# A change to a kernel

A Trainium2 kernel in Tile for eight cores. Each change is traced through the code before it is run; then its result is given, and at the end why.

## The inputs

From the reference program:

~~~python
kernel_name = 'mk_prb_d1_jaxref_r8_bf320b'
_drawn_inputs = setup_float32
def setup_float32(seed: int=0):
    np.random.seed(seed)
    _w = jnp.asarray
    def _L0_attn_setup():
        import jax, jax.numpy as jnp
        import numpy as np
        B, S, D, H = (2, 256, 256, 16)
        HD = D // H
        NEG = jnp.float32(-1000000000.0)
        key = jax.random.key(0)
        ks = jax.random.split(key, 6)
        slopes = np.array([2 ** (-8.0 * (i + 1) / H) for i in range(H)], dtype=np.float32)
        return {'hidden_states': jax.random.normal(ks[0], (B, S, D), jnp.float32), 'qkv_w': jax.random.normal(ks[1], (3 * D, D), jnp.float32) * (1.0 / np.sqrt(D)), 'qkv_b': jax.random.normal(ks[2], (3 * D,), jnp.float32) * 0.01, 'out_w': jax.random.normal(ks[3], (D, D), jnp.float32) * (1.0 / np.sqrt(D)), 'out_b': jax.random.normal(ks[4], (D,), jnp.float32) * 0.01, 'alibi_slopes': jnp.asarray(slopes)}
    _L0_attn_in = _L0_attn_setup()
    def _L0_ffn_setup():
        import jax, jax.numpy as jnp
        import numpy as np
        B, S, H = (1, 128, 256)
        F = 128
        E = 16
        K = 2
        NS = 1
        ROUTE_SCALE = 1.0
        key = jax.random.key(0)
        ks = jax.random.split(key, 8)
        def w(k, shape, fan_in):
            return jax.random.normal(k, shape, jnp.float32) * fan_in ** (-0.5)
        return {'hidden_states': jax.random.normal(ks[0], (B, S, H), jnp.float32), 'gate_w': w(ks[1], (H, E), H), 'expert_bias': jnp.zeros((E,), jnp.float32), 'shared_gate_w': w(ks[2], (H, F * NS), H), 'shared_up_w': w(ks[3], (H, F * NS), H), 'shared_down_w': w(ks[4], (F * NS, H), F * NS), 'experts_gate_up': w(ks[5], (E, H, 2 * F), H), 'experts_down': w(ks[6], (E, F, H), F)}
    _L0_ffn_in = _L0_ffn_setup()
    _d = {'L0_attn_hidden_states': _L0_attn_in['hidden_states'], 'L0_attn_qkv_w': _L0_attn_in['qkv_w'], 'L0_attn_qkv_b': _L0_attn_in['qkv_b'], 'L0_attn_out_w': _L0_attn_in['out_w'], 'L0_attn_out_b': _L0_attn_in['out_b'], 'L0_attn_alibi_slopes': _L0_attn_in['alibi_slopes'], 'L0_ffn_gate_w': _L0_ffn_in['gate_w'], 'L0_ffn_expert_bias': _L0_ffn_in['expert_bias'], 'L0_ffn_shared_gate_w': _L0_ffn_in['shared_gate_w'], 'L0_ffn_shared_up_w': _L0_ffn_in['shared_up_w'], 'L0_ffn_shared_down_w': _L0_ffn_in['shared_down_w'], 'L0_ffn_experts_gate_up': _L0_ffn_in['experts_gate_up'], 'L0_ffn_experts_down': _L0_ffn_in['experts_down']}
    _x0 = _d['L0_attn_hidden_states']
    _d['L0_attn_hidden_states'] = jax.random.normal(jax.random.fold_in(jax.random.key(0), 1), (2, 1024, 256), dtype=_x0.dtype)
    del _x0
    return _d
def setup_float32(seed=0):
    import zlib
    import numpy as np
    out = dict(_drawn_inputs(seed))
    spreads = {'L0_ffn_expert_bias': (0.0, 0.1)}
    factors = {'L0_attn_qkv_b': 5.958, 'L0_attn_out_b': 7.617}
    for name, (base, spread) in spreads.items():
        noise = np.random.default_rng([zlib.crc32(name.encode()), seed]).standard_normal(out[name].shape)
        drawn = base * np.exp(spread * noise) if base else spread * noise
        out[name] = jnp.asarray(drawn.astype(out[name].dtype))
    for name, factor in factors.items():
        out[name] = (out[name] * factor).astype(out[name].dtype)
    return out
def setup_inputs():
    return {k: jnp.asarray(v).astype(jnp.bfloat16) for k, v in setup_float32(0).items()}
~~~

## The kernel

This version passes the check below.

~~~python
import numpy as np
import ml_dtypes
import concourse.bass as bass
from concourse import mybir
from concourse.replica_groups import (
    CoreAddress,
    get_dma_mask_from_physical,
    logical_to_physical_core_id,
)
BF = mybir.dt.bfloat16
F32 = mybir.dt.float32
U32 = mybir.dt.uint32
ALU = mybir.AluOpType
ACTF = mybir.ActivationFunctionType
ENG = mybir.EngineType
S, D, NE, FF = 1024, 256, 16, 128
BOUND_A = 0.4
XNORM2 = 257.0 * 1.02
HEADROOM = 72.0
DEN_MIN = 7e-33
GROUP = [list(range(8))]
def input_shard_spec():
    return {"L0_attn_hidden_states": ("core_a", None, None)}
def _tables():
    ident = np.eye(128, dtype=np.float32)
    k, q = np.mgrid[0:128, 0:128]
    mask = np.where(k > q, -1e30, 0.0).astype(np.float32)
    t = np.arange(S)
    pos = np.zeros((128, 2, S), np.float32)
    for g in range(4):
        pos[32 * g + 16, 1] = (t // 128) * 128
        pos[32 * g + 17, 1] = t % 128
        pos[32 * g + 18, 0] = -((t // 128) * 128)
        pos[32 * g + 19, 0] = -(t % 128)
    bf = ml_dtypes.bfloat16
    return np.concatenate([ident, mask], axis=1).astype(bf), pos.astype(bf)
class _Buf:
    def __init__(self, pool, make):
        self.pool, self.make, self.users, self.slot, self.t = pool, make, [], None, None
class _Task:
    pass
class Sched:
    COUNT = {"w": 2, "sc": 2, "av": 1}
    LAT = {"PE": 200, "ACT": 150, "DVE": 130, "POOL": 110, None: 0}
    def __init__(self):
        self.tasks = []
    def buf(self, pool, make):
        return _Buf(pool, make)
    def add(self, eng, dur, fn, deps, prio, at=0, acq=(), use=(), mode="f", after=()):
        t = _Task()
        t.alts = eng if isinstance(eng, dict) else {eng: dur}
        t.multi = isinstance(eng, dict)
        t.fn, t.deps, t.prio, t.at, t.acq, t.mode = fn, list(deps), prio, at, list(acq), mode
        t.after = list(after)
        t.start = t.end = t.eng = None
        t.coll = False
        t.idx = len(self.tasks)
        for b in list(acq) + list(use):
            b.users.append(t)
        self.tasks.append(t)
        return t
    def run(self, free, warm):
        slots = {p: [None] * n for p, n in self.COUNT.items()}
        free = dict(free)
        pemode = "f"
        todo = list(self.tasks)
        done = []
        def slot_time(pool, need):
            times = []
            for i, b in enumerate(slots[pool]):
                if b is None:
                    times.append((0, i))
                elif all(u.end is not None for u in b.users):
                    times.append((max(u.end + self.LAT[u.eng] for u in b.users), i))
            times.sort()
            return times[:need] if len(times) >= need else None
        while todo:
            cands = []
            for t in todo:
                if any(d.end is None for d in t.deps + t.after):
                    continue
                st = None
                base = t.at
                ok = True
                if t.acq:
                    st = slot_time(t.acq[0].pool, len(t.acq))
                    if st is None:
                        ok = False
                    else:
                        base = max(base, st[-1][0])
                if not ok:
                    continue
                best = None
                for e, d in t.alts.items():
                    r = base
                    for x in t.deps:
                        same = x.eng == e and e == "PE"
                        r = max(r, x.end + (0 if same else self.LAT[x.eng]))
                    s = max(r, free[e]) if e else r
                    if e == "PE" and t.mode != pemode:
                        d = d + 109
                    if best is None or s + d < best[0] + best[1]:
                        best = (s, d, e)
                cands.append((best, t, st))
            assert cands, [t.idx for t in todo]
            s0 = min(c[0][0] for c in cands)
            eng = next(c[0][2] for c in cands if c[0][0] == s0)
            pick = min((c for c in cands if c[0][2] == eng and c[0][0] <= s0 + (120 if eng else 0)), key=lambda c: (c[1].prio, c[1].idx))
            (s, d, e), t, st = pick
            t.start, t.end, t.eng = s, s + d, e
            if e:
                free[e] = s + d
            if e == "PE":
                pemode = t.mode
            if t.acq:
                for (_, i), b in zip(st, t.acq):
                    slots[b.pool][i] = b
                    b.slot = i
            todo.remove(t)
            done.append(t)
        self.order = sorted((t for t in done if t.fn), key=lambda t: (t.start, t.idx))
        cut = max(i for i, t in enumerate(self.order) if t.coll) + 1
        self.rest = self.order[cut:]
        self.order = self.order[:cut]
        first_down = min((t.start for t in done if getattr(t, "down", False)), default=10**9)
        pe_end = None
        for t in self.order:
            if t.eng == "PE":
                if pe_end is not None and t.start < first_down:
                    gap = t.start - pe_end
                    if gap > 420:
                        warm(int((gap - 130) // 290))
                pe_end = t.end
            self.emit(t)
    def finish(self):
        for t in self.rest:
            self.emit(t)
    def emit(self, t):
        for b in t.acq:
            b.t = b.make(f"{b.pool}{b.slot}")
        t.fn(t.eng) if t.multi else t.fn()
def kernel(tc, ins, outs):
    nc = tc.nc
    full = {k: v[tuple(slice(None) for _ in v.shape)] for k, v in ins.items()}
    x = full["L0_attn_hidden_states"][0]
    out = outs[0]
    qkv_w, qkv_b = full["L0_attn_qkv_w"], full["L0_attn_qkv_b"]
    out_w, out_b = full["L0_attn_out_w"], full["L0_attn_out_b"]
    slopes = full["L0_attn_alibi_slopes"]
    gate_w, ebias = full["L0_ffn_gate_w"], full["L0_ffn_expert_bias"]
    sg_w, su_w, sd_w = (full["L0_ffn_shared_gate_w"], full["L0_ffn_shared_up_w"], full["L0_ffn_shared_down_w"])
    e_gu, e_dn = full["L0_ffn_experts_gate_up"], full["L0_ffn_experts_down"]
    np_const, np_pos = _tables()
    d_const = nc.inline_tensor(np_const, name="tbl_const")
    d_pos = nc.inline_tensor(np_pos, name="tbl_pos")
    d_comb = nc.dram_tensor("comb_bounce", [2, NE, 128], BF)
    with (
        tc.sbuf_pool(name="cst", bufs=1) as cst,
        tc.sbuf_pool(name="wk", bufs=4) as wk,
        tc.sbuf_pool(name="wb", bufs=17) as wb,
        tc.sbuf_pool(name="sm", bufs=8) as sm,
        tc.psum_pool(name="pss", bufs=1) as pss,
        tc.psum_pool(name="psw", bufs=1) as psw,
        tc.psum_pool(name="psa", bufs=1) as psa,
    ):
        def T(shape, dt, name):
            return cst.tile(shape, dt, name=name)
        pid_p = nc.gpsimd.partition_id()
        ip = pid_p % 4
        junk = T([128, 512], BF, "junk")
        xt = T([128, 8, D], BF, "xt")
        wn = T([64, 3, D], BF, "wn")
        const = T([128, 256], BF, "const")
        pos = T([128, 2, S], BF, "pos")
        R = T([4, 2, 4, 32], BF, "R")
        slp = T([4, 4], BF, "slp")
        sla = T([128, 16], BF, "sla")
        vb = T([128, 64], BF, "vb")
        won = T([128, 2, D], BF, "won")
        gw = T([128, 2, NE], BF, "gw")
        eb = T([128, NE], BF, "eb")
        ob = T([128, D], BF, "ob")
        wgu = [T([128, 2, 2, D], BF, f"wgu{k}") for k in range(8)]
        wd = [T([128, 4, D], BF, f"wd{k}") for k in range(4)]
        wsh = T([128, 2, 2, FF], BF, "wsh")
        wsd = T([128, D], BF, "wsd")
        nc.vector.memset(junk[:], 0.0)
        nc.vector.memset(R[:], 0.0)
        xr = x.rearrange("(kb p) h -> p kb h", p=128)
        nc.sync.dma_start(out=xt[:, 0:2, :], in_=xr[:, 0:2, :])
        nc.scalar.dma_start(out=xt[:, 2:4, :], in_=xr[:, 2:4, :])
        nc.sync.dma_start(out=xt[:, 4:6, :], in_=xr[:, 4:6, :])
        nc.scalar.dma_start(out=const[:], in_=d_const[:, :])
        nc.scalar.dma_start(out=xt[:, 6:8, :], in_=xr[:, 6:8, :])
        nc.gpsimd.dma_start(
            out=wn[:],
            in_=qkv_w.rearrange("(s r o) h -> r o s h", s=3, r=4)[bass.ds(ip, 1)].rearrange("u o s h -> (u o) s h"),
        )
        nc.gpsimd.dma_start(
            out=vb[:],
            in_=qkv_b[512:768].rearrange("(r n) -> r n", r=4)[bass.ds(ip, 1)].broadcast_to([128, 64]),
        )
        nc.sync.dma_start(out=R[:, 0, :, 0:16], in_=qkv_b[0:256].rearrange("(hg g d) -> hg g d", g=4, d=16))
        nc.sync.dma_start(out=R[:, 1, :, 0:16], in_=qkv_b[256:512].rearrange("(hg g d) -> hg g d", g=4, d=16))
        nc.sync.dma_start(out=slp[:], in_=slopes[:].rearrange("(hg g) -> hg g", g=4))
        nc.sync.dma_start(out=pos[:, :, 0:512], in_=d_pos[:, :, 0:512])
        nc.sync.dma_start(out=pos[:, :, 512:1024], in_=d_pos[:, :, 512:1024])
        nc.sync.dma_start(out=sla[:], in_=slopes[:].rearrange("(o n) -> o n", o=1).broadcast_to([128, 16]))
        nc.sync.dma_start(out=gw[:], in_=gate_w.rearrange("(p c) e -> p c e", c=2))
        nc.sync.dma_start(out=eb[:], in_=ebias[:].rearrange("(o n) -> o n", o=1).broadcast_to([128, NE]))
        nc.sync.dma_start(out=ob[:], in_=out_b[:].rearrange("(o n) -> o n", o=1).broadcast_to([128, D]))
        nc.sync.dma_start(out=wsh[:, :, 0, :], in_=sg_w.rearrange("(p c) f -> p c f", c=2))
        nc.sync.dma_start(out=wsh[:, :, 1, :], in_=su_w.rearrange("(p c) f -> p c f", c=2))
        gur = e_gu.rearrange("e (p c) f -> p e c f", c=2)
        dnr = e_dn.rearrange("e p f -> p e f")
        for k in range(8):
            nc.sync.dma_start(out=wgu[k][:], in_=gur[:, 2 * k : 2 * k + 2, :, :])
            if k == 2:
                nc.sync.dma_start(out=won[:], in_=out_w.rearrange("(t p) h -> p t h", p=128))
                nc.sync.dma_start(out=wsd[:], in_=sd_w[:, :])
            if k >= 4:
                nc.sync.dma_start(out=wd[k - 4][:], in_=dnr[:, 4 * k - 16 : 4 * k - 12, :])
        ident = const[:, 0:128]
        mask = const[:, 128:256]
        wqk = T([128, 2, 2, 4, 32], BF, "wqk")
        wvT = T([128, 2, 64], BF, "wvT")
        va = T([128, 8, 4, 17], BF, "va")
        ones = T([128, 128], BF, "ones")
        iota = T([128, NE], F32, "iota")
        epst = T([128, 1], F32, "epst")
        junk_one = T([128, 272], BF, "junk_one")
        nc.vector.memset(junk_one[:], 1.0)
        snd = [T([128, 8, 64], BF, f"snd{t}") for t in range(2)]
        rcv = [T([128, 8, 64], BF, f"rcv{t}") for t in range(2)]
        mhalf = T([128, 8], F32, "mhalf")
        dume = T([128, 1], F32, "dume")
        gsb = T([16, 8, 16], BF, "gsb")
        gab = T([16, 4, 16], BF, "gab")
        gx = T([128, 1], F32, "gx")
        nsl = T([128, 16], F32, "nsl")
        nb = T([128, 1], F32, "nb")
        negc = T([128, 1], F32, "negc")
        flg = T([128, 2, 16], BF, "flg")
        flagi = T([1, 1], mybir.dt.int32, "flagi")
        fbk = T([128, 8, 64], BF, "fbk")
        ve = T([128, 8], F32, "ve")
        nc.vector.memset(wqk[:], 0.0)
        nc.vector.memset(va[:, :, :, 16:17], 1.0)
        nc.vector.memset(ones[:], 1.0)
        nc.vector.memset(mhalf[:], -0.5)
        nc.vector.memset(epst[:], 1e-5)
        nc.vector.memset(dume[:], 0.0)
        for t in range(2):
            nc.vector.memset(snd[t][:], 0.0)
        nc.gpsimd.iota(iota[:], pattern=[[1, NE]], base=0, channel_multiplier=0, allow_small_or_imprecise_dtypes=True)
        pid_v = nc.vector.partition_id()
        iv, bv = pid_v % 4, (pid_v // 4) * 4
        mv = T([128, 8, 2], F32, "mv")
        rs = T([128, 8], F32, "rs")
        xn = T([128, 8, D], BF, "xn")
        xnT = T([128, 2, S], BF, "xnT")
        QK = T([128, 2, S], BF, "QK")
        xq = T([128, 2, 2, 128], BF, "xq")
        xo = T([128, 2, D], BF, "xo")
        xob = T([128, 2, D], F32, "xob")
        coli = T([128, 2], F32, "coli")
        combB = T([128, 2, NE, 128], BF, "combB")
        woT = T([128, 2, D], BF, "woT")
        po = psa.tile([128, 2, 256], F32, name="po")
        resA = T([128, D], BF, "resA")
        gathA = T([128, 8, D], BF, "gathA")
        gath = T([128, 8, D], BF, "gath")
        lraw = T([128, 3, NE], F32, "lraw")
        xoT = T([128, 2, 256], BF, "xoT")
        cm = T([128, 2, NE], BF, "rcm")
        nm = T([128, 2], F32, "nm")
        hr = T([128, 2], F32, "hr")
        rsc = T([128, 2, NE], F32, "rsc")
        sb = T([128, 2, NE], F32, "rsb")
        m8 = T([128, 2, 8], F32, "m8")
        i8 = T([128, 2, 8], U32, "i8")
        f8 = T([128, 2, 2], F32, "f8")
        o0 = T([128, 2, NE], F32, "o0")
        o1 = T([128, 2, NE], F32, "o1")
        dn = T([128, 2], F32, "dn")
        cT = T([16, 2, 128], BF, "cT")
        sch = Sched()
        add = sch.add
        PE, ACT, DVE, POOL = "PE", "ACT", "DVE", "POOL"
        def slot(pool, shape, dt, name):
            return sch.buf(pool, lambda tag: pools[pool].tile(shape, dt, name=name, tag=tag))
        pools = {"w": psw, "sc": pss}
        def warm(n):
            for _ in range(n):
                nc.tensor.matmul(po[:].rearrange("p t f -> p (t f)"), junk[:, 0:128], junk[:], start=True, stop=True, skip_group_check=True)
        sts = {}
        def bn(k):
            def f():
                sts[k] = sm.tile([128, 6], F32, name="st", tag="st")
                nc.vector.bn_stats(sts[k][:], xt[:, k, :])
            return f
        xarr = [11137, 11137, 11500, 11500, 12050, 12050, 12700, 12700]
        bnt = [add(DVE, 335, bn(k), [], k, at=xarr[k]) for k in range(8)]
        agt = [add(DVE, 75, (lambda k=k: nc.vector.bn_aggr(mv[:, k, :], sts[k][:])), [bnt[k]], k + 1.5) for k in range(8)]
        sqA = add(ACT, 190, lambda: nc.scalar.activation(rs[:, 0:4], mv[:, 0:4, 1], ACTF.Sqrt, bias=epst[:]), agt[:4], 0)
        tab = add(ACT, 1377, lambda: nc.scalar.activation(dume[:], dume[:], ACTF.Exp), [sqA], 0)
        rcA = add(DVE, 94, lambda: nc.vector.reciprocal(rs[:, 0:4], rs[:, 0:4]), [sqA], 0)
        def rsB():
            nc.gpsimd.tensor_scalar(ve[:, 4:8], mv[:, 4:8, 1], 1e-5, None, ALU.add)
            nc.gpsimd.tensor_tensor(rs[:, 4:8], ve[:, 4:8], mhalf[:, 4:8], ALU.pow)
        rB = add(POOL, 1300, rsB, agt[4:], 0)
        rr = [rcA] * 4 + [rB] * 4
        apt = [
            add(DVE, 256, (lambda k=k: nc.vector.tensor_scalar(xn[:, k, :], xt[:, k, :], mv[:, k, 0:1], rs[:, k : k + 1], ALU.subtract, ALU.mult)), [rr[k]], 1 + k // 4 * 14)
            for k in range(8)
        ]
        bw = slot("w", [128, 2, 3, 64], BF, "pw")
        def wT():
            for c in range(2):
                for s in range(3):
                    nc.tensor.transpose(bw.t[:, c, s, :], wn[:, s, bass.ds(c, 128, step=2)], ident[0:64, 0:64])
        def wE():
            nc.scalar.mul(wqk[:, :, 0, :, 0:16], bw.t[:, :, 0, :].rearrange("p c (g d) -> p c g d", d=16), 0.25)
            nc.scalar.copy(wqk[:, :, 1, :, 0:16], bw.t[:, :, 1, :].rearrange("p c (g d) -> p c g d", d=16))
            nc.scalar.copy(wvT[:], bw.t[:, :, 2, :])
        wTt = add(PE, 285, wT, [], 0, at=13900, acq=[bw])
        wEt = add(ACT, 474, wE, [wTt], 0, use=[bw])
        def colp():
            nc.gpsimd.tensor_scalar(R[:, 0, :, 0:16], R[:, 0, :, 0:16], 0.25, None, ALU.mult)
            for r in (0, 1):
                nc.gpsimd.tensor_copy(R[:, 0, :, 16 + r], slp[:])
                nc.gpsimd.tensor_copy(R[:, 1, :, 18 + r], slp[:])
        cp = add(POOL, 836, colp, [], 0, at=13200)
        bc = slot("w", [128, 2, 4], BF, "pc")
        def colT():
            for r in range(2):
                nc.tensor.transpose(bc.t[:, r, :], R[:, r].rearrange("p g d -> p (g d)"), ident[0:4, 0:4])
        ct = add(PE, 120, colT, [cp], 5, acq=[bc])
        colt = add(DVE, 67, lambda: nc.vector.tensor_copy(coli[:], bc.t[:, :, bass.ds(iv, 1)].rearrange("p r o -> p (r o)")), [ct], 3, use=[bc])
        xT = {}
        for h in range(2):
            for c in range(2):
                bt_ = slot("w", [128, 512], BF, "pt")
                def tr(h=h, c=c, b=bt_):
                    for j in range(4):
                        nc.tensor.transpose(b.t[:, 128 * j : 128 * j + 128], xn[:, 4 * h + j, bass.ds(c, 128, step=2)], ident)
                def ev(eng, h=h, c=c, b=bt_):
                    (nc.vector.tensor_copy if eng == DVE else nc.scalar.copy)(xnT[:, c, 512 * h : 512 * h + 512], b.t[:])
                t0 = add(PE, 224, tr, apt[4 * h : 4 * h + 4], 2 + h * 14, acq=[bt_])
                xT[h, c] = add({DVE: 331, ACT: 478}, None, ev, [t0], 2 + h * 14, use=[bt_])
        bg_ = slot("w", [128, 3, 128], F32, "pgr")
        def g0():
            for sg in range(8):
                o = bg_.t[0:16, 0, 16 * sg : 16 * sg + 16]
                for c in range(2):
                    w = wqk[:, c, sg // 4, sg % 4, 0:16]
                    nc.tensor.matmul(o, w, w, start=(c == 0), stop=False)
                r = R[:, sg // 4, sg % 4, 0:16]
                nc.tensor.matmul(o, r, r, start=False, stop=True)
        def g2():
            for g in range(4):
                nc.tensor.matmul(bg_.t[0:16, 1, 16 * g : 16 * g + 16], gsb[:, g, :], gsb[:, 4 + g, :], start=True, stop=True)
        def g8():
            nc.vector.tensor_reduce(gx[:], bg_.t[:, 2, 0:64], mybir.AxisListType.X, ALU.max)
            nc.vector.scalar_tensor_tensor(negc[:], gx[:], -XNORM2 / (2 * BOUND_A), nb[:], ALU.mult, ALU.add)
        def gsl():
            nc.vector.tensor_scalar(nsl[:], sla[:], float(S - 1), 0.0, ALU.mult, ALU.min)
            nc.vector.tensor_reduce(nb[:], nsl[:], mybir.AxisListType.X, ALU.min)
            nc.vector.tensor_scalar(nb[:], nb[:], HEADROOM - XNORM2 * 0.5 * BOUND_A, None, ALU.add)
        gs = add(DVE, 330, gsl, [], 2.7, at=14500)
        c = add(PE, 700, g0, [wEt, cp], 1, acq=[bg_])
        c = add(ACT, 190, lambda: nc.scalar.copy(gsb[:].rearrange("p s i -> p (s i)"), bg_.t[0:16, 0, :]), [c], 1, use=[bg_])
        c = add(PE, 110, g2, [c], 1, use=[bg_])
        c = add(ACT, 190, lambda: nc.scalar.activation(gab[:].rearrange("p s i -> p (s i)"), bg_.t[0:16, 1, 0:64], ACTF.Abs), [c], 1, use=[bg_])
        c = add(PE, 70, lambda: nc.tensor.matmul(bg_.t[:, 2, 0:64], ones[0:16, :], gab[:].rearrange("p s i -> p (s i)"), start=True, stop=True), [c], 1, use=[bg_])
        shift = add(DVE, 330, g8, [c, gs], 2.7, use=[bg_])
        kt, qt, vt = {}, {}, {}
        for h in range(2):
            tok = slice(512 * h, 512 * h + 512)
            pr = 3 + 14 * h
            if h == 0:
                bk = slot("sc", [128, 2, 512], F32, "pk")
            else:
                bk = slot("w", [128, 512], F32, "pk")
            bq = slot("w", [128, 512], F32, "pq")
            bv_ = slot("w", [128, 4, 64], F32, "pv")
            def kview(bk=bk, h=h):
                return bk.t[:, 1, :] if h == 0 else bk.t[:]
            def kp(kview=kview, tok=tok):
                nc.tensor.matmul(kview(), ident, pos[:, 1, tok], start=True, stop=False)
            def km(kview=kview, tok=tok, h=h):
                for c in range(2):
                    nc.tensor.matmul(kview(), wqk[:, c, 1].rearrange("p g d -> p (g d)"), xnT[:, c, tok], start=(h == 1 and c == 0), stop=(c == 1))
            def ke(kview=kview, tok=tok, h=h):
                if h == 0:
                    nc.scalar.activation(QK[:, 1, tok], kview(), ACTF.Identity, bias=coli[:, 1:2])
                else:
                    nc.vector.scalar_tensor_tensor(QK[:, 1, tok], kview(), coli[:, 1:2], pos[:, 1, tok], ALU.add, ALU.add)
            def qm(bq=bq, tok=tok):
                for c in range(2):
                    nc.tensor.matmul(bq.t[:], wqk[:, c, 0].rearrange("p g d -> p (g d)"), xnT[:, c, tok], start=(c == 0), stop=(c == 1))
            def qe(bq=bq, tok=tok):
                nc.vector.scalar_tensor_tensor(QK[:, 0, tok], bq.t[:], coli[:, 0:1], pos[:, 0, tok], ALU.add, ALU.add)
            def vm(bv_=bv_, h=h):
                for j in range(4):
                    for c in range(2):
                        nc.tensor.matmul(bv_.t[:, j, :], xnT[:, c, 512 * h + 128 * j : 512 * h + 128 * j + 128], wvT[:, c, :], start=(c == 0), stop=(c == 1))
            def vec(bv_=bv_, h=h):
                nc.vector.tensor_add(
                    va[:, 4 * h : 4 * h + 4, :, 0:16],
                    bv_.t[:].rearrange("p k (g d) -> p k g d", d=16),
                    vb[:].rearrange("p (g d) -> p g d", d=16).unsqueeze(1).broadcast_to([128, 4, 4, 16]),
                )
            xs = [xT[h, 0], xT[h, 1]]
            if h == 0:
                k0 = add(PE, 263, kp, [], pr, at=15000, acq=[bk], after=[apt[3]])
                k1 = add(PE, 526, km, [k0, wEt] + xs, pr, use=[bk])
                kt[h] = add(ACT, 571, ke, [k1, colt], pr, use=[bk])
            else:
                k1 = add(PE, 526, km, [wEt] + xs, pr, acq=[bk])
                kt[h] = add(DVE, 663, ke, [k1, colt], pr, use=[bk])
            q1 = add(PE, 526, qm, xs + [wEt], pr + 0.1, acq=[bq])
            qt[h] = add(DVE, 663, qe, [q1, colt], pr, use=[bq], at=16500)
            v1 = add(PE, 280, vm, xs + [wEt], pr + 0.5, acq=[bv_])
            vt[h] = add(DVE, 335, vec, [v1], pr + 0.6, use=[bv_])
        oq = [
            add(DVE, 135, (lambda t=t: nc.vector.tensor_copy(xq[:, :, t, :], xnT[:, :, 512 * t : 512 * t + 512].rearrange("p c (i q) -> p c i q", i=4)[:, :, bass.ds(iv, 1), :].rearrange("p c o q -> p c (o q)"))),
                [xT[t, 0], xT[t, 1]], 3.5 + 14 * t)
            for t in range(2)
        ]
        ox = add(POOL, 550, lambda: nc.gpsimd.tensor_copy(xo[:], xt[:].rearrange("p (t i) h -> p t i h", t=2)[:, :, bass.ds(ip, 1), :].rearrange("p t o h -> p (t o) h")), [], 1, at=13200)
        xb = add(POOL, 1105, lambda: nc.gpsimd.tensor_add(xob[:], xo[:], ob[:].unsqueeze(1).broadcast_to([128, 2, D])), [ox], 30, at=17000)
        bx = slot("w", [128, 2, 2, 128], BF, "pxo")
        def xoTr():
            for c in range(2):
                for tt in range(2):
                    nc.tensor.transpose(bx.t[:, c, tt, :], xo[:, tt, bass.ds(c, 128, step=2)], ident)
        def xoE(eng):
            (nc.vector.tensor_copy if eng == DVE else nc.scalar.copy)(xoT[:], bx.t[:].rearrange("p c t q -> p c (t q)"))
        r0 = add(PE, 224, xoTr, [ox], 10, acq=[bx])
        r1 = add({DVE: 331, ACT: 478}, None, xoE, [r0], 10, use=[bx])
        bl = slot("w", [128, 3, NE], F32, "pl")
        def plm():
            for tt in range(2):
                for c in range(2):
                    nc.tensor.matmul(bl.t[:, tt, :], xoT[:, c, 128 * tt : 128 * tt + 128], gw[:, c, :], start=(c == 0), stop=(c == 1))
            for c in range(2):
                nc.tensor.matmul(bl.t[:, 2, :], ones[:], gw[:, c, :], start=(c == 0), stop=(c == 1))
        r2 = add(PE, 170, plm, [r1], 10, acq=[bl], at=17500)
        r3 = add(DVE, 115, lambda: nc.vector.tensor_copy(lraw[:], bl.t[:]), [r2], 10, use=[bl])
        def ra():
            nc.vector.tensor_scalar(nm[:], mv[:].rearrange("p (t i) s -> p t i s", t=2)[:, :, bass.ds(iv, 1), 0].rearrange("p t o -> p (t o)"), -1.0, None, ALU.mult)
            nc.vector.tensor_scalar(hr[:], rs[:].rearrange("p (t i) -> p t i", t=2)[:, :, bass.ds(iv, 1)].rearrange("p t o -> p (t o)"), 0.5, None, ALU.mult)
        def rb():
            for tt in range(2):
                nc.vector.scalar_tensor_tensor(rsc[:, tt, :], lraw[:, 2, :], nm[:, tt : tt + 1], lraw[:, tt, :], ALU.mult, ALU.add)
        def rc_():
            for tt in range(2):
                nc.scalar.activation(rsc[:, tt, :], rsc[:, tt, :], ACTF.Tanh, scale=hr[:, tt : tt + 1])
        def each(f):
            return lambda: [f(tt) for tt in range(2)]
        P = 15
        c = add(DVE, 140, ra, [rB, rcA] + agt, P)
        c = add(DVE, 292, rb, [c, r3], P)
        c = add(ACT, 400, rc_, [c], P)
        c = add(DVE, 85, lambda: nc.vector.tensor_scalar(rsc[:], rsc[:], 0.5, 0.5, ALU.mult, ALU.add), [c], P)
        c = add(DVE, 102, lambda: nc.vector.tensor_add(sb[:], rsc[:], eb[:].unsqueeze(1).broadcast_to([128, 2, NE])), [c], P)
        c = add(DVE, 170, each(lambda tt: nc.vector.max(m8[:, tt, :], sb[:, tt, :])), [c], P)
        c = add(DVE, 170, each(lambda tt: nc.vector.max_index(i8[:, tt, :], m8[:, tt, :], sb[:, tt, :])), [c], P)
        c = add(DVE, 71, lambda: nc.vector.tensor_copy(f8[:], i8[:, :, 0:2]), [c], P)
        def oneh(tt):
            nc.vector.scalar_tensor_tensor(o0[:, tt, :], iota[:], f8[:, tt, 0:1], rsc[:, tt, :], ALU.is_equal, ALU.mult)
            nc.vector.scalar_tensor_tensor(o1[:, tt, :], iota[:], f8[:, tt, 1:2], rsc[:, tt, :], ALU.is_equal, ALU.mult)
        c = add(DVE, 584, each(oneh), [c], P)
        c = add(DVE, 170, each(lambda tt: nc.vector.scalar_tensor_tensor(o0[:, tt, :], o0[:, tt, :], 1.0, o1[:, tt, :], ALU.mult, ALU.add, accum_out=dn[:, tt : tt + 1])), [c], P)
        c = add(DVE, 70, lambda: nc.vector.tensor_scalar(dn[:], dn[:], 1e-20, 2.0, ALU.add, ALU.mult), [c], P)
        c = add(DVE, 81, lambda: nc.vector.reciprocal(dn[:], dn[:]), [c], P)
        c = add(DVE, 276, each(lambda tt: nc.vector.tensor_scalar(cm[:, tt, :], o0[:, tt, :], dn[:, tt : tt + 1], None, ALU.mult)), [c], P)
        bm = slot("w", [16, 2, 128], BF, "pcm")
        c = add(PE, 120, each(lambda tt: nc.tensor.transpose(bm.t[:, tt, :], cm[:, tt, :], ident)), [c], P, acq=[bm])
        def cTe():
            nc.vector.tensor_copy(cT[:], bm.t[:])
            nc.sync.dma_start(out=d_comb[:, :, :].rearrange("t e q -> e t q"), in_=cT[:])
            for t in range(2):
                nc.sync.dma_start(
                    out=combB[:, t].rearrange("p e q -> p (e q)"),
                    in_=d_comb[t].rearrange("(o e) q -> o (e q)", o=1).broadcast_to([128, 2048]),
                )
        c = add(DVE, 198, cTe, [c], P, use=[bm])
        comb = [add(None, 5600 + 1600 * t, None, [c], P) for t in range(2)]
        bs = {}
        WARR = [17700 + 800 * k for k in range(8)]
        def expert(k, t, prio):
            shared = k == 8
            bg = slot("w", [128, 2, 2, 128], F32, "pg")
            def mm():
                if shared:
                    for w in range(2):
                        for c in range(2):
                            nc.tensor.matmul(bg.t[:, :, w, :], wsh[:, c, w, :], xq[:, c], start=(c == 0), stop=(c == 1))
                else:
                    for j in range(2):
                        for w in range(2):
                            for c in range(2):
                                nc.tensor.matmul(bg.t[:, j, w, :], wgu[k][:, j, c, 128 * w : 128 * w + 128], xq[:, c, t, :], start=(c == 0), stop=(c == 1))
            def th():
                bs["t", k, t] = wk.tile([128, 2, 128], F32, name="t", tag="t")
                nc.scalar.activation(bs["t", k, t][:], bg.t[:, :, 0, :], ACTF.Tanh, scale=0.5)
            def fa():
                bs["a", k, t] = wk.tile([128, 2, 128], BF, name="a", tag="a")
                nc.vector.scalar_tensor_tensor(bs["a", k, t][:], bs["t", k, t][:], 1.0, bg.t[:, :, 0, :], ALU.add, ALU.mult)
            def fb():
                bs[k, t] = wb.tile([128, 2, 128], BF, name="b", tag="b")
                if shared:
                    nc.vector.scalar_tensor_tensor(bs[k, t][:], bs["a", k, t][:], 0.5, bg.t[:, :, 1, :], ALU.mult, ALU.mult)
                else:
                    nc.vector.tensor_mul(bs[k, t][:], bs["a", k, t][:], bg.t[:, :, 1, :])
            def fh():
                h = wb.tile([128, 2, 128], BF, name="h", tag="h")
                nc.gpsimd.tensor_mul(h[:], bs[k, t][:], combB[:, t, 2 * k : 2 * k + 2, :])
                bs[k, t] = h
            p0 = add(PE, 528, mm, [oq[t]] if not shared else oq, prio, acq=[bg], at=16500 if shared else WARR[k])
            p1 = add(ACT, 264, th, [p0], prio - 2, use=[bg])
            p2 = add(DVE, 335, fa, [p1], prio - 2, use=[bg])
            p3 = add(DVE, 335, fb, [p2], prio - 2, use=[bg])
            if not shared:
                p3 = add(POOL, 625, fh, [p3, comb[t]], prio)
            return p3
        state = {"po": True}
        def down(k, t, prio, dep):
            def f():
                for j in range(2):
                    if k == 8:
                        tt, rw = j, wsd[:]
                    else:
                        tt, rw = t, wd[k // 2][:, 2 * (k % 2) + j, :]
                    nc.tensor.matmul(po[:, tt, :], bs[k, t][:, j, :], rw, start=state["po"], stop=False, skip_group_check=True)
                    state["po"] = False
            d = add(PE, 262, f, [dep], prio, at=25000 + 800 * (k // 2))
            d.down = True
            return d
        dA, dB = [], []
        order = [(k, 0) for k in range(8)] + [(8, 0)] + [(k, 1) for k in range(8)]
        for n, (k, t) in enumerate(order):
            e = expert(k, t, 22 + 2.0 * n)
            d = down(k, t, 26 + 1.2 * n if n < 9 else 42 + n, e)
            if k == 8 or t == 0:
                dA.append(d)
            if k == 8 or t == 1:
                dB.append(d)
        bo = slot("w", [128, 2, 2, 128], BF, "pwo")
        def woT_():
            for c in range(2):
                for t in range(2):
                    nc.tensor.transpose(bo.t[:, c, t, :], won[:, t, 128 * c : 128 * c + 128], ident)
        def woE(eng):
            (nc.vector.tensor_copy if eng == DVE else nc.scalar.copy)(woT[:], bo.t[:].rearrange("p c t o -> p c (t o)"))
        w0 = add(PE, 224, woT_, [], 35, acq=[bo], at=27000)
        w1 = add({DVE: 331, ACT: 478}, None, woE, [w0], 35, use=[bo])
        half_units = [
            [[(0, 0, 512)], [(1, 0, 384), (3, 384, 128)], [(2, 0, 256)]],
            [[(4, 0, 512)], [(5, 0, 384), (7, 384, 128)], [(6, 0, 256)]] + [[(kb, 0, 512)] for kb in range(4)],
        ]
        groups = [(h, u) for h in range(2) for u in half_units[h]]
        ng = len(groups)
        Ps = {}
        bav = [sch.buf("av", lambda tag: psa.tile([128, 512], F32, name="av", tag=tag)) for _ in range(2)]
        avs = {0: [], 1: []}
        def avv(h):
            return bav[h].t[:, 0:272].rearrange("p (q g d) -> p q g d", q=4, g=4)
        def fden(h):
            nc.vector.tensor_scalar(flg[:, h, :].rearrange("p (q g) -> p q g", g=4), avv(h)[:, :, :, 16], DEN_MIN, None, ALU.is_lt)
        hold = None
        for m, (h, pieces) in enumerate(groups):
            prio = 4 + 4.5 * m
            sc = [slot("sc", [128, 2, 512], F32, "sc") for _ in range(2)]
            width = sum(n for _, _, n in pieces)
            def fs(sc=sc, h=h, pieces=pieces):
                seen = set()
                for kb, off, n in pieces:
                    if kb >= 4 * h:
                        for hp in range(2):
                            for hh in range(2):
                                nc.tensor.matmul(sc[hp].t[:, hh, off : off + 128], ident, mask, start=(hp, hh) not in seen, stop=False, skip_group_check=True)
                                seen.add((hp, hh))
                q1 = 512 * h + 512
                for kb, off, n in pieces:
                    for hp in range(2):
                        for hh in range(2):
                            lo, hi = 32 * (2 * hp + hh), 32 * (2 * hp + hh) + 32
                            nc.tensor.matmul(sc[hp].t[:, hh, off : off + n], QK[lo:hi, 1, 128 * kb : 128 * kb + 128], QK[lo:hi, 0, q1 - n : q1],
                                             start=(hp, hh) not in seen, stop=True, tile_position=(lo, 0), skip_group_check=True)
                            seen.add((hp, hh))
            nd = sum(kb >= 4 * h for kb, _, _ in pieces)
            qk = [kt[h], qt[h], kt[0]]
            s0 = add(PE, 264 * nd + 109 + width // 2 + 10, fs, qk, prio, acq=sc, mode="r")
            for hp in range(2):
                def fe(m=m, hp=hp, sc=sc, width=width):
                    Ps[m, hp] = wk.tile([128, 2, 512], BF, name="P", tag="P")
                    nc.scalar.activation(Ps[m, hp][:, :, 0:width], sc[hp].t[:, :, 0:width], ACTF.Exp, bias=negc[:])
                e0 = add(ACT, 51 + int(width / 0.6), fe, [s0, tab, shift], prio + 0.1 * hp - 3, use=[sc[hp]])
                def fv(m=m, hp=hp, h=h, pieces=pieces, begin=(hp == 0 and (m == 0 or groups[m - 1][0] != h))):
                    av = avv(h)
                    for kb, off, n in pieces:
                        for qi in range(4 - n // 128, 4):
                            c0 = off + 128 * qi - (512 - n)
                            for hh in range(2):
                                g = 2 * hp + hh
                                nc.tensor.matmul(av[:, qi, g, :], Ps[m, hp][:, hh, c0 : c0 + 128], va[:, kb, g, :],
                                                 start=begin, stop=(kb == (3 if h else min(2, qi))), skip_group_check=True)
                                begin = False
                isf = hp == 0 and (m == 0 or groups[m - 1][0] != h)
                prev = avs[h][-1:]
                if hold is not None:
                    prev, hold = prev + [hold], None
                v0 = add(PE, width // 128 * 50, fv, [e0, vt[h], vt[0]] + prev, prio + 5, acq=[bav[h]] if isf else [], use=[] if isf else [bav[h]])
                avs[h].append(v0)
            if m == 2:
                fdA = add(DVE, 130, lambda: fden(0), [v0], 0, use=[bav[0]])
            if m == 5:
                hold = add(DVE, 130, lambda: fden(1), [v0], 0, use=[bav[1]])
                fdB = hold
        bfl = slot("w", [1, 32], F32, "pfl")
        c = add(PE, 60, lambda: nc.tensor.matmul(bfl.t[:], ones[:, 0:1], flg[:].rearrange("p h n -> p (h n)"), start=True, stop=True), [fdA, fdB], 0, acq=[bfl])
        fr = add(DVE, 110, lambda: nc.vector.tensor_reduce(flagi[:], bfl.t[:], mybir.AxisListType.X, ALU.max), [c], 0, use=[bfl])
        fmx = T([128, 8], F32, "fmx")
        fdn = T([128, 8], F32, "fdn")
        fnm = T([128, 1], F32, "fnm")
        fP = T([128, 128], BF, "fP")
        fPT = T([128, 128], BF, "fPT")
        facc = T([128, 16], F32, "facc")
        def exact():
            bank = bav[1].t
            ps, pt, pav = bank[:, 272:400], bank[:, 400:464].bitcast(BF), bank[:, 464:480]
            def scores(g, t, kb):
                lo = 32 * g
                nc.tensor.matmul(ps, QK[lo : lo + 32, 0, 128 * t : 128 * t + 128], QK[lo : lo + 32, 1, 128 * kb : 128 * kb + 128], start=True, stop=(kb < t), tile_position=(lo, 0), skip_group_check=True)
                if kb == t:
                    nc.tensor.matmul(ps, mask, ident, start=False, stop=True, skip_group_check=True)
            for t in range(8):
                for g in range(4):
                    for kb in range(t + 1):
                        scores(g, t, kb)
                        nc.vector.tensor_reduce(fmx[:, kb : kb + 1], ps, mybir.AxisListType.X, ALU.max)
                    nc.vector.tensor_reduce(fnm[:], fmx[:, 0 : t + 1], mybir.AxisListType.X, ALU.max)
                    nc.vector.tensor_scalar(fnm[:], fnm[:], -1.0, None, ALU.mult)
                    for kb in range(t + 1):
                        scores(g, t, kb)
                        nc.scalar.activation(fP[:], ps, ACTF.Exp, bias=fnm[:], accum_out=fdn[:, kb : kb + 1])
                        nc.tensor.transpose(pt, fP[:], ident)
                        nc.vector.tensor_copy(fPT[:], pt)
                        nc.tensor.matmul(pav, fPT[:], va[:, kb, g, 0:16], start=True, stop=True, skip_group_check=True)
                        if kb == 0:
                            nc.vector.tensor_copy(facc[:], pav)
                        else:
                            nc.vector.tensor_add(facc[:], facc[:], pav)
                    nc.vector.tensor_reduce(fnm[:], fdn[:, 0 : t + 1], mybir.AxisListType.X, ALU.add)
                    nc.vector.reciprocal(fnm[:], fnm[:])
                    nc.vector.tensor_scalar(fbk[:, t, 16 * g : 16 * g + 16], facc[:], fnm[:], None, ALU.mult)
            nc.vector.tensor_copy(snd[0][:, bass.ds(bv, 4), :], fbk[:, 0:4, :])
            nc.tensor.matmul(bank[:, 0:272], ones[:], junk_one[:], start=True, stop=False, skip_group_check=True)
        fval = {}
        def branch():
            fval["f"] = nc.values_load(flagi[0:1, 0:1], engines=[ENG.PE, ENG.Activation, ENG.DVE, ENG.Pool], min_val=0, max_val=128)
            with tc.If(fval["f"] != 0, preferred_fallthrough_block=False):
                exact()
        rcs = {}
        for h in range(2):
            def n0(h=h):
                rcs[h] = sm.tile([128, 16], F32, name="rc", tag="rc")
                r = rcs[h][:].rearrange("p (t g) -> p t g", g=4)
                if h == 0:
                    nc.vector.tensor_scalar(r, avv(h)[:, :, :, 16], DEN_MIN, None, ALU.max)
                    nc.vector.reciprocal(r, r)
                else:
                    nc.vector.reciprocal(r, avv(h)[:, :, :, 16])
            def n1(h=h):
                nc.vector.tensor_mul(
                    snd[h][:, bass.ds(bv, 4), :].rearrange("p t (g d) -> p (t g) d", d=16),
                    avv(h)[:, :, :, 0:16].rearrange("p t g d -> p (t g) d"),
                    rcs[h][:].unsqueeze(2).broadcast_to([128, 16, 16]),
                )
                if h == 1:
                    fv = nc.values_load(flagi[0:1, 0:1], engines=[ENG.DVE], min_val=0, max_val=128)
                    with tc.If(fv != 0, preferred_fallthrough_block=False):
                        nc.vector.tensor_copy(snd[1][:, bass.ds(bv, 4), :], fbk[:, 4:8, :])
            def ex(t=h):
                with tc.collective(replica_groups=GROUP, shared_outs=[rcv[t][:]], sems=1) as cc:
                    cc.remote_dma_broadcast_einops(rcv[t][:], snd[t][:], remote_sem=cc.sems[0], rearrange="R p S f -> S p R f")
                    cc.wait_inc(cc.sems[0], 16, acquire=[rcv[t][:]])
            a0 = add(DVE, 165 + 190 * (h == 0), n0, avs[h][-1:], 0, use=[bav[h]])
            a1 = add(DVE, 335, n1, [a0], 0, use=[bav[h]])
            if h == 0:
                br = add(POOL, 250, branch, [a1, fr], 0)
                br.coll = True
            a2 = add(POOL, 100, ex, [a1, br], 0)
            a2.coll = True
            a3 = add(None, 2000, None, [a2], 0)
            bp = slot("w", [128, 2, 128], F32, "pa")
            def op0(t=h, b=bp):
                for c in range(2):
                    for bb in range(2):
                        nc.tensor.matmul(b.t[:, c, :], rcv[t][:, 4 * bb + 2 * c : 4 * bb + 2 * c + 2, :].rearrange("p i f -> p (i f)"), ident, start=(bb == 0), stop=(bb == 1))
            ats = {}
            def op1(eng, t=h, b=bp, ats=ats):
                ats[t] = wk.tile([128, 2, 128], BF, name="at", tag="at")
                (nc.vector.tensor_copy if eng == DVE else nc.scalar.copy)(ats[t][:], b.t[:])
            def op2(t=h, ats=ats):
                for c in range(2):
                    nc.tensor.matmul(po[:, t, :], ats[t][:, c, :], woT[:, c, :], start=False, stop=(t == 1 and c == 1), skip_group_check=True)
            pp = 20 if h == 0 else 0
            b0 = add(PE, 268, op0, [a3], pp, acq=[bp])
            b1 = add({DVE: 335, ACT: 264}, None, op1, [b0], pp, use=[bp])
            b2 = add(PE, 262, op2, [b1, w1] + (dA if h == 0 else dB), pp)
            dst = resA[:] if h == 0 else gath[:, 0, :]
            rt = add(DVE, 335, (lambda t=h, dst=dst: nc.vector.tensor_add(dst, po[:, t, :], xob[:, t, :])), [b2, xb], pp)
            if h == 0:
                def sendA():
                    with tc.collective(replica_groups=GROUP, shared_outs=[gathA[:]], sems=1) as cc:
                        cc.remote_dma_broadcast_einops(gathA[:], resA[:], remote_sem=cc.sems[0], repeat="R p f -> S p R f")
                        cc.wait_inc(cc.sems[0], 16, acquire=[gathA[:]])
                    for b in range(2):
                        nc.sync.dma_start(
                            out=out[b, 0:512, :].rearrange("(i p) h -> p i h", p=128),
                            in_=gathA[:, 4 * b : 4 * b + 4, :],
                        )
                add(POOL, 100, sendA, [rt], pp).coll = True
        with tc.manual_schedule(engines={ENG.PE, ENG.DVE, ENG.Activation, ENG.Pool}):
            nc.scalar.activation(dume[:], dume[:], ACTF.Sqrt)
            warm(11)
            sch.run({PE: 14000, ACT: 12460, DVE: 10400, POOL: 11750}, warm)
            with tc.collective(replica_groups=GROUP, shared_outs=[gath[:]], sems=1) as cc:
                sch.finish()
                for arm in tc.SwitchCoreId([ENG.Pool, ENG.SP], n=128):
                    r = arm.logical % 8
                    base = arm.logical - r
                    to_phys = logical_to_physical_core_id(base, arm.node_id_4)
                    to = CoreAddress.from_physical(to_phys)
                    def dmask(q):
                        return get_dma_mask_from_physical(logical_to_physical_core_id(base + q, arm.node_id_4), to_phys)
                    if r == 0:
                        cc.wait_entry_barrier(synchronizes=[gath[:]])
                        cc.wait_inc(cc.sems[0], sum(bin(dmask(q)).count("1") for q in range(1, 8)), acquire=[gath[:]])
                        for b in range(2):
                            nc.sync.dma_start(
                                out=out[b, 512:1024, :].rearrange("(i p) h -> p i h", p=128),
                                in_=gath[:, 4 * b : 4 * b + 4, :],
                            )
                    else:
                        cc.remote_dma(gath[:, r, :], gath[:, 0, :], remote_sem=cc.sems[0], pid=to.pnc, routing_id=to.rid, dma_engine_mask=dmask(r))
~~~

## The check

Each version is built for the chip and then run in the instruction-level simulator with its race detector on. The run must end, and the outputs must be finite and agree with the reference within bounds. A version can fail by a data race, a semaphore race, a deadlock, NaN or inf, wrong values, a read of memory that it has not written, or a refusal by the build. The simulator fills memory that was never written with NaN and refuses most reads of bytes that still belong to an earlier tile. Tile gives a tile its slot at its first write; tiles of one tag take their slots in the order in which the code first writes them, while other ready work may be reordered; a deadlock over slots is found when the kernel is built.

## Change 1, to the kernel above

~~~diff
--- before.py
+++ after.py
@@ -196,6 +196,7 @@
             out=wn[:],
             in_=qkv_w.rearrange("(s r o) h -> r o s h", s=3, r=4)[bass.ds(ip, 1)].rearrange("u o s h -> (u o) s h"),
         )
+        nc.scalar.dma_start(out=sla[:], in_=slopes[:].rearrange("(o n) -> o n", o=1).broadcast_to([128, 16]))
         nc.gpsimd.dma_start(
             out=vb[:],
             in_=qkv_b[512:768].rearrange("(r n) -> r n", r=4)[bass.ds(ip, 1)].broadcast_to([128, 64]),
@@ -205,7 +206,6 @@
         nc.sync.dma_start(out=slp[:], in_=slopes[:].rearrange("(hg g) -> hg g", g=4))
         nc.sync.dma_start(out=pos[:, :, 0:512], in_=d_pos[:, :, 0:512])
         nc.sync.dma_start(out=pos[:, :, 512:1024], in_=d_pos[:, :, 512:1024])
-        nc.sync.dma_start(out=sla[:], in_=slopes[:].rearrange("(o n) -> o n", o=1).broadcast_to([128, 16]))
         nc.sync.dma_start(out=gw[:], in_=gate_w.rearrange("(p c) e -> p c e", c=2))
         nc.sync.dma_start(out=eb[:], in_=ebias[:].rearrange("(o n) -> o n", o=1).broadcast_to([128, NE]))
         nc.sync.dma_start(out=ob[:], in_=out_b[:].rearrange("(o n) -> o n", o=1).broadcast_to([128, D]))
@@ -234,7 +234,7 @@
         rcv = [T([128, 8, 64], BF, f"rcv{t}") for t in range(2)]
         mhalf = T([128, 8], F32, "mhalf")
         dume = T([128, 1], F32, "dume")
-        gsb = T([16, 8, 16], BF, "gsb")
+        gsb = T([128, 2, 128], BF, "gsb")
         gab = T([16, 4, 16], BF, "gab")
         gx = T([128, 1], F32, "gx")
         nsl = T([128, 16], F32, "nsl")
@@ -348,31 +348,32 @@
                     (nc.vector.tensor_copy if eng == DVE else nc.scalar.copy)(xnT[:, c, 512 * h : 512 * h + 512], b.t[:])
                 t0 = add(PE, 224, tr, apt[4 * h : 4 * h + 4], 2 + h * 14, acq=[bt_])
                 xT[h, c] = add({DVE: 331, ACT: 478}, None, ev, [t0], 2 + h * 14, use=[bt_])
-        bg_ = slot("w", [128, 3, 128], F32, "pgr")
+        bg_ = slot("w", [128, 4, 128], F32, "pgr")
         def g0():
-            for sg in range(8):
-                o = bg_.t[0:16, 0, 16 * sg : 16 * sg + 16]
+            for s in range(2):
+                o = bg_.t[:, s, :]
                 for c in range(2):
-                    w = wqk[:, c, sg // 4, sg % 4, 0:16]
+                    w = wqk[:, c, s].rearrange("p g d -> p (g d)")
                     nc.tensor.matmul(o, w, w, start=(c == 0), stop=False)
-                r = R[:, sg // 4, sg % 4, 0:16]
+                r = R[:, s].rearrange("p g d -> p (g d)")
                 nc.tensor.matmul(o, r, r, start=False, stop=True)
         def g2():
             for g in range(4):
-                nc.tensor.matmul(bg_.t[0:16, 1, 16 * g : 16 * g + 16], gsb[:, g, :], gsb[:, 4 + g, :], start=True, stop=True)
+                b = slice(32 * g, 32 * g + 16)
+                nc.tensor.matmul(bg_.t[0:16, 2, 16 * g : 16 * g + 16], gsb[b, 0, b], gsb[b, 1, b], start=True, stop=True, tile_position=(32 * g, 0))
         def g8():
-            nc.vector.tensor_reduce(gx[:], bg_.t[:, 2, 0:64], mybir.AxisListType.X, ALU.max)
+            nc.vector.tensor_reduce(gx[:], bg_.t[:, 3, 0:64], mybir.AxisListType.X, ALU.max)
             nc.vector.scalar_tensor_tensor(negc[:], gx[:], -XNORM2 / (2 * BOUND_A), nb[:], ALU.mult, ALU.add)
         def gsl():
             nc.vector.tensor_scalar(nsl[:], sla[:], float(S - 1), 0.0, ALU.mult, ALU.min)
             nc.vector.tensor_reduce(nb[:], nsl[:], mybir.AxisListType.X, ALU.min)
             nc.vector.tensor_scalar(nb[:], nb[:], HEADROOM - XNORM2 * 0.5 * BOUND_A, None, ALU.add)
-        gs = add(DVE, 330, gsl, [], 2.7, at=14500)
-        c = add(PE, 700, g0, [wEt, cp], 1, acq=[bg_])
-        c = add(ACT, 190, lambda: nc.scalar.copy(gsb[:].rearrange("p s i -> p (s i)"), bg_.t[0:16, 0, :]), [c], 1, use=[bg_])
-        c = add(PE, 110, g2, [c], 1, use=[bg_])
-        c = add(ACT, 190, lambda: nc.scalar.activation(gab[:].rearrange("p s i -> p (s i)"), bg_.t[0:16, 1, 0:64], ACTF.Abs), [c], 1, use=[bg_])
-        c = add(PE, 70, lambda: nc.tensor.matmul(bg_.t[:, 2, 0:64], ones[0:16, :], gab[:].rearrange("p s i -> p (s i)"), start=True, stop=True), [c], 1, use=[bg_])
+        gs = add(DVE, 330, gsl, [], 2.7, at=16000)
+        c = add(PE, 650, g0, [wEt, cp], 1, acq=[bg_])
+        c = add(ACT, 264, lambda: nc.scalar.copy(gsb[:], bg_.t[:, 0:2, :]), [c], 1, use=[bg_])
+        c = add(PE, 110, g2, [c], 1, use=[bg_], mode="r")
+        c = add(ACT, 190, lambda: nc.scalar.activation(gab[:].rearrange("p s i -> p (s i)"), bg_.t[0:16, 2, 0:64], ACTF.Abs), [c], 1, use=[bg_])
+        c = add(PE, 70, lambda: nc.tensor.matmul(bg_.t[:, 3, 0:64], ones[0:16, :], gab[:].rearrange("p s i -> p (s i)"), start=True, stop=True), [c], 1, use=[bg_])
         shift = add(DVE, 330, g8, [c, gs], 2.7, use=[bg_])
         kt, qt, vt = {}, {}, {}
         for h in range(2):
~~~

### Trace

1. Hunks in order.
 - The load of `sla` goes from `nc.sync` to `nc.scalar`, after the last `xt` load there.
 - The old `nc.sync` load of `sla` is deleted.
 - `gsb` changes from [16, 8, 16] to [128, 2, 128] BF.
 - `bg_` (pool "w") grows from [128, 3, 128] to [128, 4, 128] F32.
 - `g0` computes two 128x128 Gram matrices instead of eight 16x16 ones.
 - `g2` multiplies diagonal blocks read at partitions 32g, with `tile_position=(32 * g, 0)`, into row 2 of `bg_`.
 - `g8` and the last matmul move from row 2 to row 3.
 - `gs` gets `at=16000`; durations change and `g2` gets `mode="r"`.

2. `sla` load. Could `gsl` read `sla` before it lands, or could two loads write it? Only one load remains, and it is traced before `sch.run` emits `nc.vector.tensor_scalar(nsl[:], sla[:], ...)`. Tile derives a semaphore wait from that read-after-write whatever queue issues the DMA. The load neither casts nor transposes, so the scalar queue may carry it. The tile `sla` is created above the moved line. Closed.

3. Space. `gsb` goes from 256 bytes per partition to 512, which is small. `bg_` is 4·128·4 = 2048 bytes, exactly one bank. The PSUM total is "sc" 2 slots of 2 banks, "w" 2 of 1, "av" 1 and `po` 1, so 4+2+1+1 = 8 banks. It fits, and the tag size is unchanged, since the "pt", "pk" and "pq" users of "w" also lie within one bank.

4. `g0`, first trip s=0: `o = bg_.t[:, 0, :]`, columns 0..127. c=0 starts, c=1 adds, and `R[:, 0]` flattened to [4, 128] adds and stops. At s=1 columns 128..255 start a new group in the same bank. Does that `start` spoil s=0? It clears bits, not data, and the s=0 group is already stopped, so nothing adds to it again. All these matmuls use full columns and rows from partition 0, so they share row groups and stay in queue order.

5. Are all bytes that `g0` now reads written? It formerly read columns 0..15 of each head group; now it reads all 32. `nc.vector.memset(wqk[:], 0.0)` and `nc.vector.memset(R[:], 0.0)` fill the padding. `colp` puts slopes at 16, 17 in `R[:, 0]` and at 18, 19 in `R[:, 1]`; `g0` depends on `cp` and is emitted after it. The extra entries are finite, and the slopes contribute only to rows or columns outside 32g..32g+15, apart from cross blocks that are not read. For g=1, `gsb[32:48, 0, 32:48]` is the Gram of the same 16 columns that the old `sg=1` used. Values agree.

6. The copy. `nc.scalar.copy(gsb[:], bg_.t[:, 0:2, :])` covers [128, 2, 128] on both sides, both rows fully written by `g0`. Tile orders it after `g0` on PE, and `g2` after it. No unwritten read appears.

7. `g2` operands. `b = slice(32 * g, 32 * g + 16)`: for g=0 partitions 0..15, g=1 32..47, g=2 64..79, g=3 96..111. Each start matches the row tile 32g, and the output starts at partition 0, column tile 0. The Trainium skill's tensor engine page asks for that agreement. Legal in shape: 16 rows contracted, M=16, N=16.

8. `g2` destinations. The output is `bg_.t[0:16, 2, 16 * g : 16 * g + 16]`. Row 2 begins at byte 1024 of the bank, so the four outputs are bytes 1024..1087, 1088..1151, 1152..1215 and 1216..1279. All four lie in the one bank that `bg_` fills, on partitions 0..15, quadrant 0. Question: what keeps the four from running together?

9. Before the change, all operands were `gsb[:, g, :]` on partitions 0..15, so all four matmuls used row group 0 and could not run side by side. Now g=0..3 use four disjoint row groups. The loop issues them back to back with no wait, no other engine and no instruction of a shared row group between them. The Trainium skill's tensor engine page describes such tiles as concurrent, with starts about 4 ns apart, while one 16-column matmul takes far longer through fill and drain.

10. Does Tile separate them? Two PE instructions get queue order only, with no semaphore, and that is not enough across row tiles of one tiling mode writing one bank and quadrant. The Trainium skill's PSUM page says that different row tiles cannot access one bank at the same time, that software must synchronise them, and that two such writes into one bank × quadrant raise the collision at 4 or more fp32 columns. Here each writes 16 columns. Disjoint columns do not help, since the conflict is by bank and quadrant.

11. Does the ordered completion of matmuls close it? They end in program order, but overlapping drains still write the same bank in the same period. Order of completion says nothing about exclusive access. It does not close.

12. Is the same pattern already tolerated in `fs`? There `lo = 32 * (2 * hp + hh)` writes `sc[hp].t[:, hh, ...]`: each (hp, hh) is its own 2 KiB bank, so row tile 0, 32, 64, 96 map to four separate banks, and a later piece returns to a bank with the same row tile. The mask matmuls there span all rows and share every row group. In `exact`, successive `scores` of different g are separated by DVE and ACT work on `ps`. So neither place puts two independent row tiles into one bank together. `g2` is the first to do so.

13. Remaining places. `mode="r"` only adds 109 to a modelled duration, and inserts nothing between the four matmuls. The last matmul writes row 3 (bytes 1536..1791) from `gab`, which waits on ACT's Abs of row 2, so it is ordered after `g2`. `g8` reads row 3 after it. Moving `gs` to 16000 keeps `[c, gs]` as deps of `shift`, so `nb` is written before use; `negc` is still written before any Exp. Deadlock: `bg_` is released by `shift`, whose deps never need its slot. Closed.

14. Ranking. The only fault found is the four row-tiled matmuls of `g2` sharing one bank and quadrant with nothing ordering them. It is met early, in every core and on every schedule. Shapes, space, values and waits elsewhere hold. The forecast is a data race in the form of a PSUM bank conflict in `g2`; the remaining doubt is whether the simulator's detector models PE writes from different row tiles as concurrent.

Verdict before the run: it fails with a data race (chance of passing: 21 in 100).

### Result

The version failed with a data race.

~~~text
concourse.bass_interp.WorkerRaceCondition: Worker process crashed during simulation: 1 (exit code 1), 2 (exit code 1), 3 (exit code 1), 4 (exit code 1), 5 (exit code 1), 6 (exit code 1), 7 (exit code 1), 8 (exit code 1)
Worker 1 raised bass_rust.PsumBankConflict: PSUM bank conflict (core 0): PE WRITE(pgr_320) and the earlier PE WRITE(pgr_320) both use PSUM bank 4, partitions 0-31, and nothing orders them: the earlier instruction is PE instruction #72 and engine PE is only synchronized with PE instructions through #62. PSUM collision: two Tensor Engine matmuls from different row tiles (stationary operands at SBUF partitions 0 and 32, tiling mode 32x32) write the same PSUM bank quadrant (partitions 0-15 and 0-15) without ordering. The PE array runs different row tiles of one tiling mode concurrently; on trn2 th [cut]
Prior Instruction I-341 :  PE Matmult out=[dt.float32@pgr_320_set+256:[[512, 16], [1, 16]]] in=[dt.bfloat16@gsb_192_set+128:[[256, 16], [1, 16]], dt.bfloat16@gsb_192_set:[[256, 16], [1, 16]]] start_tensor_calc=True stop_tensor_calc=True tile_size=(32, 32) tile_position=(0, 0) ldweights=False  layer=timed_kernel
Current Instruction I-342 :  PE Matmult out=[dt.float32@pgr_320_set+272:[[512, 16], [1, 16]]] in=[dt.bfloat16@gsb_192_set+8352:[[256, 16], [1, 16]], dt.bfloat16@gsb_192_set+8224:[[256, 16], [1, 16]]] start_tensor_calc=True stop_tensor_calc=True tile_size=(32, 32) tile_position=(32, 0) ldweights=False  layer=timed_kernel
Prior Instruction Traceback:
File "kernel.py", line 732, in kernel
sch.run({PE: 14000, ACT: 12460, DVE: 10400, POOL: 11750}, warm)
File "kernel.py", line 134, in run
self.emit(t)
File "kernel.py", line 141, in emit
t.fn(t.eng) if t.multi else t.fn()
File "kernel.py", line 363, in 
~~~

## Trying a fix

Steps 8 to 10 found this. I-341 is the g=0 matmul of `g2` (`tile_position=(0, 0)`, `pgr_320` offset 256) and I-342 the g=1 one (`(32, 0)`, offset 272): bank 4, partitions 0-15, unordered. Contracting all 128 rows of zero-padded Gram blocks leaves no separate row tiles.

~~~diff
--- before.py
+++ after.py
@@ -246,4 +246,5 @@
         ve = T([128, 8], F32, "ve")
         nc.vector.memset(wqk[:], 0.0)
+        nc.vector.memset(gsb[:], 0.0)
         nc.vector.memset(va[:, :, :, 16:17], 1.0)
         nc.vector.memset(ones[:], 1.0)
@@ -358,8 +359,12 @@
                 r = R[:, s].rearrange("p g d -> p (g d)")
                 nc.tensor.matmul(o, r, r, start=False, stop=True)
+        def g1():
+            for g in range(4):
+                b = slice(32 * g, 32 * g + 16)
+                nc.scalar.copy(gsb[b, :, b], bg_.t[b, 0:2, b])
         def g2():
             for g in range(4):
                 b = slice(32 * g, 32 * g + 16)
-                nc.tensor.matmul(bg_.t[0:16, 2, 16 * g : 16 * g + 16], gsb[b, 0, b], gsb[b, 1, b], start=True, stop=True, tile_position=(32 * g, 0))
+                nc.tensor.matmul(bg_.t[0:16, 2, 16 * g : 16 * g + 16], gsb[:, 0, b], gsb[:, 1, b], start=True, stop=True)
         def g8():
             nc.vector.tensor_reduce(gx[:], bg_.t[:, 3, 0:64], mybir.AxisListType.X, ALU.max)
@@ -371,6 +376,6 @@
         gs = add(DVE, 330, gsl, [], 2.7, at=16000)
         c = add(PE, 650, g0, [wEt, cp], 1, acq=[bg_])
-        c = add(ACT, 264, lambda: nc.scalar.copy(gsb[:], bg_.t[:, 0:2, :]), [c], 1, use=[bg_])
-        c = add(PE, 110, g2, [c], 1, use=[bg_], mode="r")
+        c = add(ACT, 760, g1, [c], 1, use=[bg_])
+        c = add(PE, 110, g2, [c], 1, use=[bg_])
         c = add(ACT, 190, lambda: nc.scalar.activation(gab[:].rearrange("p s i -> p (s i)"), bg_.t[0:16, 2, 0:64], ACTF.Abs), [c], 1, use=[bg_])
         c = add(PE, 70, lambda: nc.tensor.matmul(bg_.t[:, 3, 0:64], ones[0:16, :], gab[:].rearrange("p s i -> p (s i)"), start=True, stop=True), [c], 1, use=[bg_])
~~~

All four `g2` matmuls now span every row group, so queue order suffices for their shared bank. The memset zeroes every row outside 32g..32g+15 in the columns read, so each 128-row sum equals the old 16-row product. The four copies keep input and output on the same partitions, and no tile grows. What remains is the longer modelled ACT task, which may reorder later tasks and expose a fault that the first one hid. Chance of passing: 86 in 100.

The patched version passed the check.

The run confirms that `g2` no longer conflicts and that the outputs agree; the patched version was not run on a chip. The patch cures the fault, since all four matmuls now use every row group. It gives up the row tiling of `g2` with its `mode="r"`, and the single copy into `gsb`, now four plus a memset. It keeps the two 128x128 Gram matrices. No run tested the new duration 760 alone.

## Why change 1 failed

The deciding rule is on the Trainium skill's PSUM page, which step 10 cites: different row tiles of one tiling mode may not write one bank and quadrant unordered. Before the change every operand of `g2` lay on partitions 0-15, one row tile, so queue order was enough. That page measured error 1004 at 4 or more fp32 columns; here there are 16, so by that measurement a chip would raise the error too (not run).

The trace in hindsight. Steps 8 to 10 decided it, and they hold. Step 13 is loose twice: `mode="r"` also sets `pemode`, so a following "f" task on PE pays 109 as well, and the Exp of `tab` on `dume` is emitted without waiting for `negc`, which it does not read. Neither bears on the result. The doubt left in step 14, whether the detector models row tiles as concurrent, is settled by the message. The first run stopped at `g2`; the patched version ran to the end with `fs` unchanged, which supports step 12's clearance of `fs`. For `exact` it shows less, since that code runs only where the flag `flagi` is not 0.

To carry over. When small matmuls are moved to different row tiles by reading their operands at partitions 32g, check that no two of them of one tiling mode in different row tiles write the same PSUM bank and quadrant with nothing beyond queue order between them, whether or not they are neighbours in the queue, since disjoint columns do not separate them.
